# Linear attention followed by a top-two mixture of experts, by batch

A Trainium2 kernel in raw Bass, and a series of changes to it. Each change is traced through the code, then its result is given.

Each batch is normalised, passed through linear attention, added back into `x_sb`, normalised again and sent through a top-two mixture of experts. With `HW == 512` a batch is eight tiles of 128 tokens, handled as two halves of four. Every engine runs its own program; on the four compute engines it is the attention of batch 0 first, then a `Fori` loop whose `experts(b - 1, b)` mixes the expert work of one batch with the attention of the next, and at the end `experts(B - 1, None)`. In the expert part the tensor engine fills `h_ps`, the scalar engine writes `hidden`, the tensor engine sums into `y_ps`, the vector engine scales by `combine_all`, and gpsimd adds into `acc`. Named semaphores that only count up order the engines, and most waits give a total computed from `b`, `h` and `e`.

## The inputs

The reference program's inputs, by name, type and shape:

~~~text
L0_attn_x: float32 [4, 1024, 128]
L0_attn_wq: float32 [128, 128]
L0_attn_wk: float32 [128, 128]
L0_attn_wv: float32 [128, 128]
L0_attn_wo: float32 [128, 128]
L0_attn_bo: float32 [128]
L0_ffn_router_w: float32 [8, 128]
L0_ffn_w1: float32 [8, 256, 128]
L0_ffn_b1: float32 [8, 256]
L0_ffn_w2: float32 [8, 128, 256]
L0_ffn_b2: float32 [8, 128]
~~~

## The kernel

This version passes the check below.

~~~python
from contextlib import ExitStack
import concourse.bass as bass
from concourse import mybir
P = 128
F32 = mybir.dt.float32
F32R = mybir.dt.float32r
ALU = mybir.AluOpType
ACT = mybir.ActivationFunctionType
AX_X = mybir.AxisListType.X
ds = bass.ds
LN_EPS = 1e-5
DEN_EPS = 1e-6
BELOW_ALL = -3.0e38
def attention_moe_program(nc, x, wqT, wkvT, woT, bo, routerT, w1T, b1T, w2T, b2T, out):
    B, S, D = x.shape
    E = routerT.shape[1]
    F = w1T.shape[1] // E
    FC = F // P
    TPB = S // P
    HALF = TPB // 2
    NH = 16
    DH = D // NH
    HW = HALF * P
    assert D == P and HW == 512 and TPB * E <= P
    with ExitStack() as ctx:
        def sb(name, shape, dt=F32):
            return ctx.enter_context(nc.sbuf_tensor(name, shape, dt))
        def ps(name, shape):
            return ctx.enter_context(nc.psum_tensor(name, shape, F32))
        def sem(name):
            return ctx.enter_context(nc.semaphore(name))
        wq_sb = sb("wq_sb", [P, D])
        wkv_sb = sb("wkv_sb", [P, 2, D])
        wo_sb = sb("wo_sb", [P, D])
        bo_sb = sb("bo_sb", [P, D])
        router_sb = sb("router_sb", [P, E])
        w1_sb = sb("w1_sb", [P, E * F])
        w1_hi = sb("w1_hi", [P, E * F], F32R)
        w1_lo = sb("w1_lo", [P, E * F], F32R)
        b1_sb = sb("b1_sb", [P, E * FC])
        w2_sb = sb("w2_sb", [P, E * FC, D])
        b2_sb = sb("b2_sb", [P, E])
        ident = sb("ident", [P, P])
        head_mask = sb("head_mask", [P, P])
        head_cols = sb("head_cols", [P, NH])
        rank = sb("rank", [P, TPB, E])
        minus_half = sb("minus_half", [P, TPB])
        x_sb = sb("x_sb", [P, B * TPB * D])
        ln1_parts = sb("ln1_parts", [P, TPB, 6])
        ln1_mv = sb("ln1_mv", [P, TPB, 2])
        ln1_ve = sb("ln1_ve", [P, TPB])
        ln1_rstd = sb("ln1_rstd", [P, TPB])
        xn1 = sb("xn1", [P, TPB, D])
        xn1T = sb("xn1T", [P, 2, HW])
        exp_q = sb("exp_q", [P, 2, HW])
        qfT = sb("qfT", [P, 2, HW])
        exp_k = sb("exp_k", [P, 2, HW])
        kf = sb("kf", [P, TPB, D])
        v_ones = sb("v_ones", [P, TPB, D + 4])
        kv_heads = sb("kv_heads", [P, D])
        ksum_heads = sb("ksum_heads", [P, NH])
        den = sb("den", [P, TPB * NH])
        rden = sb("rden", [P, TPB, NH])
        att = sb("att", [P, TPB, D])
        attT = sb("attT", [P, 2, HW])
        ln2_parts = sb("ln2_parts", [P, TPB, 6])
        ln2_mv = sb("ln2_mv", [P, TPB, 2])
        ln2_ve = sb("ln2_ve", [P, TPB])
        ln2_rstd = sb("ln2_rstd", [P, TPB])
        xn2 = sb("xn2", [P, TPB, D])
        xn2T = sb("xn2T", [P, TPB * P])
        xn2_hi = sb("xn2_hi", [P, B * TPB * P], F32R)
        xn2_lo = sb("xn2_lo", [P, B * TPB * P], F32R)
        logits = sb("logits", [P, TPB, E])
        rt_a = sb("rt_a", [P, TPB, E])
        rt_b = sb("rt_b", [P, TPB, E])
        first = sb("first", [P, TPB, E])
        second = sb("second", [P, TPB, E])
        top1 = sb("top1", [P, TPB])
        top2 = sb("top2", [P, TPB])
        best = sb("best", [P, TPB])
        gap = sb("gap", [P, TPB])
        tanh_gap = sb("tanh_gap", [P, TPB])
        prob1 = sb("prob1", [P, TPB])
        prob2 = sb("prob2", [P, TPB])
        combine = sb("combine", [P, TPB, E])
        combineT = sb("combineT", [TPB * E, P])
        combine_all = sb("combine_all", [P, 2, E, HW])
        hidden = sb("hidden", [P, 2, FC, HW])
        scaled = sb("scaled", [P, 2, HW])
        acc = sb("acc", [P, 2, HW])
        combine_dram = nc.dram_tensor("combine_dram", [B * TPB * E, P], F32, kind="Internal").ap()
        work = [ps("work0", [P, 512]), ps("work1", [P, 512])]
        kv_ps = ps("kv_ps", [P, 512])
        h_ps = [[ps(f"h_ps{s}{c}", [P, 512]) for c in range(FC)] for s in range(2)]
        y_ps = ps("y_ps", [P, 512])
        den_ps = kv_ps[:, 256:256 + TPB * NH]
        logit_ps = kv_ps[:, 384:384 + TPB * E]
        combT_ps = kv_ps[0:TPB * E, 0:P]
        NAMES = """w_attn w_moe x_in consts zeros
            split passed
            ln1_parts_done ln1_mv_done ln1_ve_done ln1_rstd_done xn1_done xn1T_ps xn1T_done bo_added
            q_ps exp_q_done exp_q_min qf_done k_ps exp_k_done exp_k_min kf_done v_ps v_done
            kv_sum kv_done num_ps den_done rden_done att_done attT_ps attT_done x1_ps x1_done
            ln2_parts_done ln2_mv_done ln2_ve_done ln2_rstd_done xn2_done xn2T_ps xn2_hi_done xn2T_done xn2_lo_done
            logit_done route gap_done tanh_done combine_done combT_done combT_copied comb_stored comb_in0 comb_in1
            h_done gelu_done y_done scaled_done acc_done outT_done out_done out_stored""".split()
        s = {n: sem(n) for n in NAMES}
        def wait_apart(eng, name, value):
            eng.wait_ge(s[name], value)
            eng.sem_inc(s["passed"], 1)
        def token_cols(b, j, n):
            return ds((b * TPB + j) * P, n * P)
        x_dram = x.rearrange("b (p j) d -> b p (j d)", j=TPB)
        out_dram = out.rearrange("b (p j) d -> b p (j d)", j=TPB)
        def load_x(sp, b):
            if isinstance(b, int):
                src = x_dram[b]
            else:
                src = x_dram[ds(b, 1)].rearrange("o p n -> (o p) n")
            sp.dma_start(x_sb[:, token_cols(b, 0, TPB)], src).then_inc(s["x_in"], 16)
        def spread_combine(sp, b, half):
            src = combine_dram[ds(b * (TPB * E) + half * HALF * E, HALF * E), :]
            src = src.rearrange("(j e) p -> e j p", e=E)
            for e in range(E):
                sp.dma_start(combine_all[:, half, e, :].rearrange("q (j p) -> q j p", p=P),
                             src[e:e + 1].broadcast_to([P, HALF, P])).then_inc(s[f"comb_in{half}"], 16)
        def store_out(sp, b, half):
            sp.wait_ge(s["out_done"], b * 2 + half + 1)
            if isinstance(b, int):
                dst = out_dram[b][:, half * HALF * D:(half + 1) * HALF * D]
            else:
                dst = out_dram[ds(b, 1)].rearrange("o p n -> (o p) n")[:, half * HALF * D:(half + 1) * HALF * D]
            sp.dma_start(dst, x_sb[:, token_cols(b, half * HALF, HALF)]).then_inc(s["out_stored"], 16)
        def store_combine(sp, b):
            sp.wait_ge(s["combT_copied"], b + 1)
            sp.dma_start(combine_dram[ds(b * (TPB * E), TPB * E), :], combineT[:, :]).then_inc(s["comb_stored"], 16)
            sp.wait_ge(s["comb_stored"], b * 16 + 16)
        def dve_ln_stats(dve, b, which):
            src_cols = x_sb
            parts, mv = (ln1_parts, ln1_mv) if which == 1 else (ln2_parts, ln2_mv)
            for j in range(TPB):
                last = nc.vector.bn_stats(parts[:, j, :], src_cols[:, token_cols(b, j, 1)])
            last.then_inc(s[f"ln{which}_parts_done"], 1)
            wait_apart(dve, f"ln{which}_parts_done", b + 1)
            for j in range(TPB):
                last = nc.vector.bn_aggr(mv[:, j, :], parts[:, j, :])
            last.then_inc(s[f"ln{which}_mv_done"], 1)
        def pool_rstd(pool, b, which):
            mv, ve, rstd = (ln1_mv, ln1_ve, ln1_rstd) if which == 1 else (ln2_mv, ln2_ve, ln2_rstd)
            wait_apart(pool, f"ln{which}_mv_done", b + 1)
            nc.gpsimd.tensor_scalar(ve[:, :], mv[:, :, 1], LN_EPS, None, ALU.add).then_inc(s[f"ln{which}_ve_done"], 1)
            pool.wait_ge(s[f"ln{which}_ve_done"], b + 1)
            nc.gpsimd.tensor_tensor(rstd[:, :], ve[:, :], minus_half[:, :], ALU.pow).then_inc(s[f"ln{which}_rstd_done"], 1)
        def dve_ln_apply(dve, b, which):
            mv, rstd, xn, done = (ln1_mv, ln1_rstd, xn1, "xn1_done") if which == 1 else (ln2_mv, ln2_rstd, xn2, "xn2_done")
            dve.wait_ge(s[f"ln{which}_rstd_done"], b + 1)
            for j in range(TPB):
                last = nc.vector.tensor_scalar(xn[:, j, :], x_sb[:, token_cols(b, j, 1)], mv[:, j, 0:1], rstd[:, j:j + 1],
                                               ALU.subtract, ALU.mult)
                if j % HALF == HALF - 1:
                    last.then_inc(s[done], 1)
        def pe_transpose_half(dst, src, half):
            for j in range(HALF):
                last = nc.tensor.transpose(dst[:, j * P:(j + 1) * P], src[:, half * HALF + j, :], ident[:, :])
            return last
        class Pe:
            def __init__(self, pe, b):
                self.pe, self.b = pe, b
            def norm1_transposed(self, h):
                pe, b = self.pe, self.b
                pe.wait_ge(s["xn1_done"], b * 2 + h + 1)
                if not isinstance(b, int) or b > 0:
                    pe.wait_ge(s["xn2_lo_done"], b * 2 - 1 + h)
                    pe.wait_ge(s["xn2T_done"], b * 2 - 1 + h)
                pe_transpose_half(work[h], xn1, h).then_inc(s["xn1T_ps"], 1)
            def queries(self, h):
                pe, b = self.pe, self.b
                pe.wait_ge(s["xn1T_done"], b * 2 + h + 1)
                nc.tensor.matmul(work[h][:, :], wq_sb[:, :], xn1T[:, h, :], start=True, stop=True).then_inc(s["q_ps"], 1)
            def keys(self, h):
                pe, b = self.pe, self.b
                pe.wait_ge(s["qf_done"], b * 2 + h + 1)
                for j in range(HALF):
                    last = nc.tensor.matmul(work[h][:, j * P:(j + 1) * P], xn1T[:, h, j * P:(j + 1) * P], wkv_sb[:, 0, :],
                                            start=True, stop=True)
                last.then_inc(s["k_ps"], 1)
            def values(self, h):
                pe, b = self.pe, self.b
                pe.wait_ge(s["kf_done"], b * 2 + h + 1)
                for j in range(HALF):
                    last = nc.tensor.matmul(work[h][:, j * P:(j + 1) * P], xn1T[:, h, j * P:(j + 1) * P], wkv_sb[:, 1, :],
                                            start=True, stop=True)
                last.then_inc(s["v_ps"], 1)
            def kv_sums(self):
                pe, b = self.pe, self.b
                pe.wait_ge(s["v_done"], b * 2 + 2)
                if not isinstance(b, int) or b > 0:
                    pe.wait_ge(s["combT_copied"], b)
                for j in range(TPB):
                    last = nc.tensor.matmul(kv_ps[:, 0:D + 1], kf[:, j, :], v_ones[:, j, 0:D + 1],
                                            start=(j == 0), stop=(j == TPB - 1))
                last.then_inc(s["kv_sum"], 1)
            def numerators(self, h):
                pe, b = self.pe, self.b
                pe.wait_ge(s["kv_done"], b + 1)
                for j in range(HALF):
                    t = h * HALF + j
                    q = qfT[:, h, j * P:(j + 1) * P]
                    nc.tensor.matmul(den_ps[:, t * NH:(t + 1) * NH], q, ksum_heads[:, :], start=True, stop=True)
                    last = nc.tensor.matmul(work[h][:, j * P:(j + 1) * P], q, kv_heads[:, :], start=True, stop=True)
                last.then_inc(s["num_ps"], 1)
            def att_transposed(self, h):
                pe, b = self.pe, self.b
                pe.wait_ge(s["att_done"], b * 2 + h + 1)
                pe_transpose_half(work[h], att, h).then_inc(s["attT_ps"], 1)
            def out_projection(self, h):
                pe, b = self.pe, self.b
                pe.wait_ge(s["attT_done"], b * 2 + h + 1)
                for j in range(HALF):
                    last = nc.tensor.matmul(work[h][:, j * P:(j + 1) * P], attT[:, h, j * P:(j + 1) * P], wo_sb[:, :],
                                            start=True, stop=True)
                last.then_inc(s["x1_ps"], 1)
            def norm2_transposed(self, h):
                pe, b = self.pe, self.b
                pe.wait_ge(s["xn2_done"], b * 2 + h + 1)
                pe_transpose_half(work[h], xn2, h).then_inc(s["xn2T_ps"], 1)
            def router(self):
                pe, b = self.pe, self.b
                pe.wait_ge(s["xn2T_done"], b * 2 + 2)
                for t in range(TPB):
                    last = nc.tensor.matmul(logit_ps[:, t * E:(t + 1) * E], xn2T[:, t * P:(t + 1) * P], router_sb[:, :],
                                            start=True, stop=True)
                last.then_inc(s["logit_done"], 1)
            def combine_transposed(self):
                pe, b = self.pe, self.b
                wait_apart(pe, "combine_done", b + 1)
                nc.tensor.transpose(combT_ps, combine[:, :, :].rearrange("p j e -> p (j e)"), ident[:, :])\
                    .then_inc(s["combT_done"], 1)
        class Act:
            def __init__(self, act, b):
                self.act, self.b = act, b
            def norm1_copy(self, h):
                self.act.wait_ge(s["xn1T_ps"], self.b * 2 + h + 1)
                nc.scalar.activation(xn1T[:, h, :], work[h][:, :], ACT.Copy).then_inc(s["xn1T_done"], 1)
            def exp_queries(self, h):
                self.act.wait_ge(s["q_ps"], self.b * 2 + h + 1)
                nc.scalar.activation(exp_q[:, h, :], work[h][:, :], ACT.Exp).then_inc(s["exp_q_done"], 1)
            def exp_keys(self, h):
                self.act.wait_ge(s["k_ps"], self.b * 2 + h + 1)
                nc.scalar.activation(exp_k[:, h, :], work[h][:, :], ACT.Exp).then_inc(s["exp_k_done"], 1)
            def values_copy(self, h):
                self.act.wait_ge(s["v_ps"], self.b * 2 + h + 1)
                nc.scalar.activation(v_ones[:, h * HALF:(h + 1) * HALF, 0:D],
                                     work[h][:, :].rearrange("p (j d) -> p j d", d=D), ACT.Copy).then_inc(s["v_done"], 1)
            def att_copy(self, h):
                self.act.wait_ge(s["attT_ps"], self.b * 2 + h + 1)
                nc.scalar.activation(attT[:, h, :], work[h][:, :], ACT.Copy).then_inc(s["attT_done"], 1)
            def norm2_copies(self, h):
                self.act.wait_ge(s["xn2T_ps"], self.b * 2 + h + 1)
                nc.scalar.activation(xn2_hi[:, token_cols(self.b, h * HALF, HALF)], work[h][:, :], ACT.Copy)\
                    .then_inc(s["xn2_hi_done"], 1)
                nc.scalar.activation(xn2T[:, h * HW:(h + 1) * HW], work[h][:, :], ACT.Copy).then_inc(s["xn2T_done"], 1)
            def tanh(self):
                self.act.wait_ge(s["gap_done"], self.b + 1)
                nc.scalar.activation(tanh_gap[:, :], gap[:, :], ACT.Tanh, scale=0.5).then_inc(s["tanh_done"], 1)
            def combine_copy(self):
                self.act.wait_ge(s["combT_done"], self.b + 1)
                if not isinstance(self.b, int) or self.b > 0:
                    self.act.wait_ge(s["comb_stored"], self.b * 16)
                nc.scalar.activation(combineT[:, :], combT_ps, ACT.Copy).then_inc(s["combT_copied"], 1)
        def pool_clamp(pool, b, which, h):
            buf = exp_q if which == "q" else exp_k
            wait_apart(pool, f"exp_{which}_done", b * 2 + h + 1)
            nc.gpsimd.tensor_scalar(buf[:, h, :], buf[:, h, :], 1.0, None, ALU.min).then_inc(s[f"exp_{which}_min"], 1)
        def pool_add_bo(pool, b):
            pool.wait_ge(s["xn1_done"], b * 2 + 2)
            for j in range(TPB):
                cols = x_sb[:, token_cols(b, j, 1)]
                last = nc.gpsimd.tensor_tensor(cols, cols, bo_sb[:, :], ALU.add)
            last.then_inc(s["bo_added"], 1)
        def dve_features(dve, b, which, h):
            buf, dst, done = (exp_q, qfT[:, h, :], "qf_done") if which == "q" else (exp_k, kf[:, h * HALF:(h + 1) * HALF, :], "kf_done")
            dve.wait_ge(s[f"exp_{which}_min"], b * 2 + h + 1)
            src, e = work[h][:, :], buf[:, h, :]
            if which == "k":
                dst = dst.rearrange("p j d -> p (j d)")
            nc.vector.scalar_tensor_tensor(dst, src, 0.0, e, ALU.max, ALU.add).then_inc(s[done], 1)
        def dve_kv(dve, b):
            dve.wait_ge(s["kv_sum"], b + 1)
            nc.vector.tensor_tensor(kv_heads[:, :], kv_ps[:, 0:D], head_mask[:, :], ALU.mult)
            nc.vector.tensor_scalar(ksum_heads[:, :], head_cols[:, :], kv_ps[:, D:D + 1], None, ALU.mult).then_inc(s["kv_done"], 1)
        def dve_den(dve, b):
            dve.wait_ge(s["num_ps"], b * 2 + 2)
            nc.vector.tensor_scalar(den[:, :], den_ps, DEN_EPS, None, ALU.add).then_inc(s["den_done"], 1)
            dve.wait_ge(s["den_done"], b + 1)
            nc.vector.reciprocal(rden[:, :, :].rearrange("p j n -> p (j n)"), den[:, :]).then_inc(s["rden_done"], 1)
            dve.wait_ge(s["rden_done"], b + 1)
        def dve_att(dve, b, h):
            r = rden[:, h * HALF:(h + 1) * HALF, :].rearrange("p j n -> p (j n)").unsqueeze(2).broadcast_to([P, HALF * NH, DH])
            nc.vector.tensor_tensor(att[:, h * HALF:(h + 1) * HALF, :].rearrange("p j (n e) -> p (j n) e", e=DH),
                                    work[h][:, :].rearrange("p (m e) -> p m e", e=DH), r, ALU.mult).then_inc(s["att_done"], 1)
        def dve_x1(dve, b, h):
            dve.wait_ge(s["x1_ps"], b * 2 + h + 1)
            if h == 0:
                dve.wait_ge(s["bo_added"], b + 1)
            cols = x_sb[:, token_cols(b, h * HALF, HALF)]
            nc.vector.tensor_tensor(cols, work[h][:, :], cols, ALU.add).then_inc(s["x1_done"], 1)
        def dve_norm2_lo(dve, b, h):
            cols = token_cols(b, h * HALF, HALF)
            dve.wait_ge(s["xn2T_done"], b * 2 + h + 1)
            nc.vector.tensor_tensor(xn2_lo[:, cols], work[h][:, :], xn2_hi[:, cols].bitcast(F32), ALU.subtract)\
                .then_inc(s["xn2_lo_done"], 1)
        ROUTE = 14
        def dve_route(dve, b):
            count = [0]
            def landed(ins):
                count[0] += 1
                ins.then_inc(s["route"], 1)
                dve.wait_ge(s["route"], b * ROUTE + count[0])
            def over_experts(a):
                return a[:, :].unsqueeze(2).broadcast_to([P, TPB, E])
            V = nc.vector
            dve.wait_ge(s["logit_done"], b + 1)
            landed(V.tensor_copy(logits[:, :, :].rearrange("p j e -> p (j e)"), logit_ps))
            def choose(values, top, chosen):
                landed(V.reduce_max(top[:, :], values[:, :, :], AX_X))
                landed(V.tensor_tensor(rt_a[:, :, :], values[:, :, :], over_experts(top), ALU.is_equal))
                landed(V.tensor_tensor(rt_a[:, :, :], rt_a[:, :, :], rank[:, :, :], ALU.mult))
                landed(V.reduce_max(best[:, :], rt_a[:, :, :], AX_X))
                landed(V.tensor_tensor(chosen[:, :, :], rt_a[:, :, :], over_experts(best), ALU.is_equal))
            choose(logits, top1, first)
            landed(V.scalar_tensor_tensor(rt_b[:, :, :], first[:, :, :], BELOW_ALL, logits[:, :, :], ALU.mult, ALU.add))
            choose(rt_b, top2, second)
            V.tensor_tensor(gap[:, :], top1[:, :], top2[:, :], ALU.subtract).then_inc(s["gap_done"], 1)
            dve.wait_ge(s["tanh_done"], b + 1)
            V.tensor_scalar(prob1[:, :], tanh_gap[:, :], 0.5, 0.5, ALU.mult, ALU.add)
            landed(V.tensor_scalar(prob2[:, :], tanh_gap[:, :], -0.5, 0.5, ALU.mult, ALU.add))
            V.tensor_tensor(first[:, :, :], first[:, :, :], over_experts(prob1), ALU.mult)
            landed(V.tensor_tensor(second[:, :, :], second[:, :, :], over_experts(prob2), ALU.mult))
            V.tensor_tensor(combine[:, :, :], first[:, :, :], second[:, :, :], ALU.add).then_inc(s["combine_done"], 1)
            assert count[0] == ROUTE
        def pe_hidden(pe, b, h, e):
            n = (b * 2 + h) * E + e
            if e == 0:
                pe.wait_ge(s["xn2_lo_done"], b * 2 + h + 1)
            if h or e or not isinstance(b, int) or b:
                pe.wait_ge(s["gelu_done"], (n - 1) * FC)
            cols = token_cols(b, h * HALF, HALF)
            for c in range(FC):
                w = slice((e * FC + c) * P, (e * FC + c + 1) * P)
                dst = h_ps[e % 2][c][:, :]
                nc.tensor.matmul(dst, w1_hi[:, w], xn2_hi[:, cols], start=True, stop=False)
                nc.tensor.matmul(dst, w1_lo[:, w], xn2_hi[:, cols], start=False, stop=False)
                nc.tensor.matmul(dst, w1_hi[:, w], xn2_lo[:, cols], start=False, stop=True).then_inc(s["h_done"], 1)
        def act_gelu(act, b, h, e):
            n = (b * 2 + h) * E + e
            if h or e or not isinstance(b, int) or b:
                act.wait_ge(s["y_done"], n - 1)
            for c in range(FC):
                act.wait_ge(s["h_done"], n * FC + c + 1)
                i = e * FC + c
                nc.scalar.activation(hidden[:, e % 2, c, :], h_ps[e % 2][c][:, :], ACT.Gelu, bias=b1_sb[:, i:i + 1])\
                    .then_inc(s["gelu_done"], 1)
        def pe_output(pe, b, h, e):
            n = (b * 2 + h) * E + e
            pe.wait_ge(s["scaled_done"], n)
            if h == 1 and e == 1:
                pe.wait_ge(s["out_done"], b * 2 + 1)
            if h == 0 and e == 0:
                pe.wait_ge(s["out_done"], b * 2)
            for c in range(FC):
                pe.wait_ge(s["gelu_done"], n * FC + c + 1)
                last = nc.tensor.matmul(y_ps[:, :], w2_sb[:, e * FC + c, :], hidden[:, e % 2, c, :],
                                        start=(c == 0), stop=(c == FC - 1))
            last.then_inc(s["y_done"], 1)
        def dve_scale(dve, b, h, e):
            n = (b * 2 + h) * E + e
            dve.wait_ge(s["y_done"], n + 1)
            if e == 0:
                dve.wait_ge(s[f"comb_in{h}"], (b + 1) * E * 16)
            if e in (1, 2) and (h > 0 or not isinstance(b, int) or b > 0):
                dve.wait_ge(s["acc_done"], (b * 2 + h) * (E - 1))
            if e > 2:
                dve.wait_ge(s["acc_done"], (b * 2 + h) * (E - 1) + e - 2)
            dst = acc[:, h, :] if e == 0 else scaled[:, e % 2, :]
            nc.vector.scalar_tensor_tensor(dst, y_ps[:, :], b2_sb[:, e:e + 1], combine_all[:, h, e, :], ALU.add, ALU.mult)\
                .then_inc(s["scaled_done"], 1)
        def pool_sum(pool, b, h, e):
            if e == 0:
                return
            pool.wait_ge(s["scaled_done"], (b * 2 + h) * E + e + 1)
            if e > 1:
                pool.wait_ge(s["acc_done"], (b * 2 + h) * (E - 1) + e - 1)
            nc.gpsimd.tensor_tensor(acc[:, h, :], acc[:, h, :], scaled[:, e % 2, :], ALU.add).then_inc(s["acc_done"], 1)
        def pe_out_transposed(pe, b, h):
            pe.wait_ge(s["acc_done"], (b * 2 + h + 1) * (E - 1))
            pe.wait_ge(s["scaled_done"], (b * 2 + h + 1) * E + 1 - h)
            for j in range(HALF):
                last = nc.tensor.transpose(y_ps[:, j * P:(j + 1) * P], acc[:, h, j * P:(j + 1) * P], ident[:, :])
            last.then_inc(s["outT_done"], 1)
        def dve_out(dve, b, h):
            dve.wait_ge(s["outT_done"], b * 2 + h + 1)
            cols = x_sb[:, token_cols(b, h * HALF, HALF)]
            nc.vector.tensor_tensor(cols, y_ps[:, :], cols, ALU.add).then_inc(s["out_done"], 1)
        block = ctx.enter_context(nc.Block())
        @block.sync
        def _(sp):
            load_x(sp, 0)
            for dst, src in ((wq_sb[:, :], wqT), (wkv_sb[:, :, :].rearrange("p a d -> p (a d)"), wkvT), (wo_sb[:, :], woT),
                             (bo_sb[:, :], bo.rearrange("(o d) -> o d", o=1).broadcast_to([P, D])), (router_sb[:, :], routerT)):
                sp.dma_start(dst, src).then_inc(s["w_attn"], 16)
            sp.dma_start(w1_sb[:, :], w1T).then_inc(s["w_moe"], 16)
            for dst, src in ((b1_sb[:, :], b1T), (w2_sb[:, :, :].rearrange("p a d -> p (a d)"), w2T), (b2_sb[:, :], b2T)):
                sp.dma_start(dst, src).then_inc(s["w_moe"], 16)
            sp.wait_ge(s["x_in"], 16)
            load_x(sp, 1)
            store_combine(sp, 0)
            spread_combine(sp, 0, 0)
            spread_combine(sp, 0, 1)
            with sp.Fori(1, B - 1) as b:
                sp.wait_ge(s["x_in"], b * 16 + 16)
                load_x(sp, b + 1)
                store_combine(sp, b)
                for half in range(2):
                    sp.wait_ge(s["scaled_done"], ((b - 1) * 2 + half + 1) * E)
                    spread_combine(sp, b, half)
                    store_out(sp, b - 1, half)
            store_combine(sp, B - 1)
            for half in range(2):
                sp.wait_ge(s["scaled_done"], ((B - 2) * 2 + half + 1) * E)
                spread_combine(sp, B - 1, half)
                store_out(sp, B - 2, half)
            for half in range(2):
                store_out(sp, B - 1, half)
            sp.wait_ge(s["out_stored"], 2 * B * 16)
        @block.gpsimd
        def _(pool):
            g = nc.gpsimd
            g.memset(ident[:, :], 0.0)
            g.memset(head_mask[:, :], 1.0)
            g.memset(head_cols[:, :], 1.0)
            g.memset(minus_half[:, :], -0.5)
            for e in range(E):
                g.memset(rank[:, :, e], float(E - e))
            g.memset(v_ones[:, :, D:D + 1], 1.0).then_inc(s["zeros"], 1)
            pool.wait_ge(s["zeros"], 1)
            g.affine_select(out=ident[:, :], in_=ident[:, :], compare_op=ALU.not_equal, fill=1.0, base=0,
                            pattern=[[-1, P]], channel_multiplier=1)
            m = head_mask[:, :].rearrange("p (n e) -> p n e", e=DH)
            g.affine_select(out=m, in_=m, compare_op=ALU.is_ge, fill=0.0, base=0,
                            pattern=[[-DH, NH], [0, DH]], channel_multiplier=1)
            g.affine_select(out=head_cols[:, :], in_=head_cols[:, :], compare_op=ALU.is_ge, fill=0.0, base=0,
                            pattern=[[-DH, NH]], channel_multiplier=1).then_inc(s["zeros"], 1)
            pool.wait_ge(s["zeros"], 2)
            g.affine_select(out=m, in_=m, compare_op=ALU.is_ge, fill=0.0, base=DH - 1,
                            pattern=[[DH, NH], [0, DH]], channel_multiplier=-1)
            g.affine_select(out=head_cols[:, :], in_=head_cols[:, :], compare_op=ALU.is_ge, fill=0.0, base=DH - 1,
                            pattern=[[DH, NH]], channel_multiplier=-1).then_inc(s["consts"], 1)
            def experts(b_moe, b_att):
                for i in range(2 * E):
                    if b_att is not None:
                        if i == 0:
                            pool_rstd(pool, b_att, 1)
                        if i == 2:
                            pool_clamp(pool, b_att, "q", 0)
                            pool_clamp(pool, b_att, "q", 1)
                        if i == 4:
                            pool_clamp(pool, b_att, "k", 0)
                            pool_clamp(pool, b_att, "k", 1)
                        if i == 6:
                            pool_add_bo(pool, b_att)
                        if i == 9:
                            pool_rstd(pool, b_att, 2)
                    pool_sum(pool, b_moe, *divmod(i, E))
            pool.wait_ge(s["w_attn"], 80)
            pool_rstd(pool, 0, 1)
            for which in "qk":
                pool_clamp(pool, 0, which, 0)
                pool_clamp(pool, 0, which, 1)
            pool_add_bo(pool, 0)
            pool_rstd(pool, 0, 2)
            with pool.Fori(1, B) as b:
                experts(b - 1, b)
            experts(B - 1, None)
        @block.scalar
        def _(act):
            act.wait_ge(s["w_moe"], 64)
            nc.scalar.activation(w1_hi[:, :], w1_sb[:, :], ACT.Copy).then_inc(s["split"], 1)
            def experts(b_moe, b_att, more):
                a = Act(act, b_att)
                for i in range(2 * E):
                    if i + 1 < 2 * E:
                        act_gelu(act, b_moe, *divmod(i + 1, E))
                    elif more:
                        act_gelu(act, b_moe + 1, 0, 0)
                    if b_att is None:
                        continue
                    for h in range(2):
                        if i == 1:
                            a.norm1_copy(h)
                        if i == 2:
                            a.exp_queries(h)
                        if i == 4:
                            a.exp_keys(h)
                        if i == 5:
                            a.values_copy(h)
                        if i == 8:
                            a.att_copy(h)
                        if i == 10:
                            a.norm2_copies(h)
                    if i == 12:
                        a.tanh()
                    if i == 13:
                        a.combine_copy()
            a = Act(act, 0)
            for step in (a.norm1_copy, a.exp_queries, a.exp_keys, a.values_copy, a.att_copy, a.norm2_copies):
                step(0)
                step(1)
            a.tanh()
            a.combine_copy()
            act_gelu(act, 0, 0, 0)
            with act.Fori(1, B) as b:
                experts(b - 1, b, True)
            experts(B - 1, None, False)
        @block.vector
        def _(dve):
            def norm2_stats(b):
                wait_apart(dve, "x1_done", b * 2 + 2)
                dve_ln_stats(dve, b, 2)
            def experts(b_moe, b_att):
                for i in range(2 * E):
                    h, e = divmod(i, E)
                    dve_scale(dve, b_moe, h, e)
                    if h == 1 and e == 0:
                        dve_out(dve, b_moe, 0)
                    if b_att is None:
                        continue
                    if i == 0:
                        wait_apart(dve, "x_in", b_att * 16 + 16)
                        dve_ln_stats(dve, b_att, 1)
                        dve_ln_apply(dve, b_att, 1)
                    if i == 3:
                        dve_features(dve, b_att, "q", 0)
                        dve_features(dve, b_att, "q", 1)
                    if i == 4:
                        dve_features(dve, b_att, "k", 0)
                        dve_features(dve, b_att, "k", 1)
                    if i == 6:
                        dve_kv(dve, b_att)
                    if i == 7:
                        dve_den(dve, b_att)
                        dve_att(dve, b_att, 0)
                        dve_att(dve, b_att, 1)
                    if i == 8:
                        dve_x1(dve, b_att, 0)
                        dve_x1(dve, b_att, 1)
                    if i == 9:
                        norm2_stats(b_att)
                        dve_ln_apply(dve, b_att, 2)
                    if i == 10:
                        dve_norm2_lo(dve, b_att, 0)
                        dve_norm2_lo(dve, b_att, 1)
                    if i == 11:
                        dve_route(dve, b_att)
                dve_out(dve, b_moe, 1)
            dve.wait_ge(s["consts"], 1)
            dve.wait_ge(s["x_in"], 16)
            dve_ln_stats(dve, 0, 1)
            dve_ln_apply(dve, 0, 1)
            dve.wait_ge(s["split"], 1)
            nc.vector.tensor_tensor(w1_lo[:, :], w1_sb[:, :], w1_hi[:, :].bitcast(F32), ALU.subtract).then_inc(s["split"], 1)
            for which in "qk":
                dve_features(dve, 0, which, 0)
                dve_features(dve, 0, which, 1)
            dve_kv(dve, 0)
            dve_den(dve, 0)
            dve_att(dve, 0, 0)
            dve_att(dve, 0, 1)
            dve_x1(dve, 0, 0)
            dve_x1(dve, 0, 1)
            norm2_stats(0)
            dve_ln_apply(dve, 0, 2)
            dve_norm2_lo(dve, 0, 0)
            dve_norm2_lo(dve, 0, 1)
            dve_route(dve, 0)
            with dve.Fori(1, B) as b:
                experts(b - 1, b)
            experts(B - 1, None)
        @block.tensor
        def _(pe):
            def experts(b_moe, b_att, more):
                a = Pe(pe, b_att)
                for i in range(2 * E):
                    h, e = divmod(i, E)
                    if i + 1 < 2 * E:
                        pe_hidden(pe, b_moe, *divmod(i + 1, E))
                    elif more:
                        pe_hidden(pe, b_moe + 1, 0, 0)
                    if b_att is not None:
                        for g in range(2):
                            if i == 4:
                                a.keys(g)
                            if i == 7:
                                a.numerators(g)
                            if i == 8:
                                a.att_transposed(g)
                        if i == 13:
                            a.combine_transposed()
                    pe_output(pe, b_moe, h, e)
                    if h == 1 and e == 0:
                        pe_out_transposed(pe, b_moe, 0)
                    if b_att is not None:
                        for g in range(2):
                            if i == 1:
                                a.norm1_transposed(g)
                            if i == 2:
                                a.queries(g)
                            if i == 5:
                                a.values(g)
                            if i == 8:
                                a.out_projection(g)
                            if i == 10:
                                a.norm2_transposed(g)
                        if i == 6:
                            a.kv_sums()
                        if i == 11:
                            a.router()
                pe_out_transposed(pe, b_moe, 1)
            pe.wait_ge(s["consts"], 1)
            pe.wait_ge(s["w_attn"], 80)
            a = Pe(pe, 0)
            for step in (a.norm1_transposed, a.queries, a.keys, a.values):
                step(0)
                step(1)
            a.kv_sums()
            for step in (a.numerators, a.att_transposed, a.out_projection, a.norm2_transposed):
                step(0)
                step(1)
            a.router()
            a.combine_transposed()
            pe.wait_ge(s["w_moe"], 64)
            pe.wait_ge(s["split"], 2)
            pe_hidden(pe, 0, 0, 0)
            with pe.Fori(1, B) as b:
                experts(b - 1, b, True)
            experts(B - 1, None, False)
def kernel(L0_attn_x, L0_attn_wq, L0_attn_wk, L0_attn_wv, L0_attn_wo, L0_attn_bo,
           L0_ffn_router_w, L0_ffn_w1, L0_ffn_b1, L0_ffn_w2, L0_ffn_b2):
    import numpy as np
    import concourse.bacc as bacc
    from concourse.bass_utils import run_bass_kernel_spmd
    def c(a):
        return np.ascontiguousarray(a)
    x = np.asarray(L0_attn_x)
    E, F, D = L0_ffn_w1.shape
    FC = F // P
    arrays = {
        "x": c(x),
        "wqT": c(np.asarray(L0_attn_wq).T),
        "wkvT": c(np.concatenate([np.asarray(L0_attn_wk).T, np.asarray(L0_attn_wv).T], axis=1)),
        "woT": c(np.asarray(L0_attn_wo).T),
        "bo": c(L0_attn_bo),
        "routerT": c(np.asarray(L0_ffn_router_w).T),
        "w1T": c(np.asarray(L0_ffn_w1).transpose(2, 0, 1).reshape(D, E * F)),
        "b1T": c(np.asarray(L0_ffn_b1).reshape(E, FC, P).transpose(2, 0, 1).reshape(P, E * FC)),
        "w2T": c(np.asarray(L0_ffn_w2).reshape(E, D, FC, P).transpose(3, 0, 2, 1).reshape(P, E * FC * D)),
        "b2T": c(np.asarray(L0_ffn_b2).T),
    }
    nc = bacc.Bacc("TRN2", target_bir_lowering=False, num_devices=1)
    args = [nc.dram_tensor(f"in_{n}", a.shape, mybir.dt.from_np(a.dtype), kind="ExternalInput").ap()
            for n, a in arrays.items()]
    out = nc.dram_tensor("out", x.shape, F32, kind="ExternalOutput").ap()
    attention_moe_program(nc, *args, out)
    r = run_bass_kernel_spmd(nc, [{f"in_{n}": a for n, a in arrays.items()}], core_ids=[0])
    return r.results[0]["out"]
~~~

## The check

Each version is built for the chip and then run in the instruction-level simulator with its race detector on. The run must end, and the outputs must be finite and agree with the reference within bounds. A version can fail by a data race (a PSUM bank conflict among them), a semaphore race, a deadlock, NaN or inf, wrong values, a read of memory that it has not written, or a refusal by the build. The simulator fills memory that was never written with NaN and refuses most reads of bytes that still belong to an earlier tile.

## Change 1, to the kernel above

~~~diff
--- before.py
+++ after.py
@@ -142,13 +142,13 @@
             for j in range(TPB):
                 last = nc.vector.bn_stats(parts[:, j, :], src_cols[:, token_cols(b, j, 1)])
             last.then_inc(s[f"ln{which}_parts_done"], 1)
-            wait_apart(dve, f"ln{which}_parts_done", b + 1)
+            dve.wait_ge(s[f"ln{which}_parts_done"], b + 1)
             for j in range(TPB):
                 last = nc.vector.bn_aggr(mv[:, j, :], parts[:, j, :])
             last.then_inc(s[f"ln{which}_mv_done"], 1)
         def pool_rstd(pool, b, which):
             mv, ve, rstd = (ln1_mv, ln1_ve, ln1_rstd) if which == 1 else (ln2_mv, ln2_ve, ln2_rstd)
-            wait_apart(pool, f"ln{which}_mv_done", b + 1)
+            pool.wait_ge(s[f"ln{which}_mv_done"], b + 1)
             nc.gpsimd.tensor_scalar(ve[:, :], mv[:, :, 1], LN_EPS, None, ALU.add).then_inc(s[f"ln{which}_ve_done"], 1)
             pool.wait_ge(s[f"ln{which}_ve_done"], b + 1)
             nc.gpsimd.tensor_tensor(rstd[:, :], ve[:, :], minus_half[:, :], ALU.pow).then_inc(s[f"ln{which}_rstd_done"], 1)
~~~

The change replaces `wait_apart` with a plain `wait_ge` on the same semaphore and value in `dve_ln_stats` and `pool_rstd`, so those two places no longer increment `passed`. Two things are to be checked: whether `bn_aggr` reads `parts` only after every `bn_stats` write of that batch has landed, and whether the first `tensor_scalar` in `pool_rstd` reads `mv` only after the last `bn_aggr` has landed.

`dve_ln_stats` issues eight `bn_stats`, one for each `j` of `TPB`, and the eighth carries the increment of `ln{which}_parts_done`. That semaphore gains one per batch and reaches `b + 1` with the eighth of batch `b`. The Trainium skill, page "VectorE: DVE Perf Modes", says that a semaphore, or one intervening vector instruction, removes the stale read between consecutive vector instructions. The eighth result has the wait in front of `bn_aggr`, and its completion stands for the seven earlier ones of the same engine too, so `parts` is complete when it is read.

The eighth `bn_aggr` increments `ln{which}_mv_done`, again once per batch. The vector queue is strict FIFO, so that completion stands for all eight columns of `mv`. The pool wait for `b + 1` precedes the `tensor_scalar` that reads `mv[:, :, 1]`, and the read follows all eight writes.

`passed` occurs in `NAMES` and in the `sem_inc` of `wait_apart`, where it is only counted up. Fewer increments of it move no wait.

Verdict: it passes the check.

Result: the version passed the check.

## Change 2, to the kernel above

This one passes the check and is taken as given; a later change starts from it.

~~~diff
--- before.py
+++ after.py
@@ -106,6 +106,9 @@
             logit_done route gap_done tanh_done combine_done combT_done combT_copied comb_stored comb_in0 comb_in1
             h_done gelu_done y_done scaled_done acc_done outT_done out_done out_stored""".split()
         s = {n: sem(n) for n in NAMES}
+        FROM_ONE = ("gelu_done", "y_done", "scaled_done", "acc_done", "out_done")
+        def counted(eng, name, n):
+            eng.wait_ge(s[name], n + 1)
         def wait_apart(eng, name, value):
             eng.wait_ge(s[name], value)
             eng.sem_inc(s["passed"], 1)
~~~

## Change 3, on top of change 2

~~~diff
--- before.py
+++ after.py
@@ -129,7 +129,7 @@
                 sp.dma_start(combine_all[:, half, e, :].rearrange("q (j p) -> q j p", p=P),
                              src[e:e + 1].broadcast_to([P, HALF, P])).then_inc(s[f"comb_in{half}"], 16)
         def store_out(sp, b, half):
-            sp.wait_ge(s["out_done"], b * 2 + half + 1)
+            counted(sp, "out_done", b * 2 + half + 1)
             if isinstance(b, int):
                 dst = out_dram[b][:, half * HALF * D:(half + 1) * HALF * D]
             else:
@@ -348,7 +348,7 @@
             if e == 0:
                 pe.wait_ge(s["xn2_lo_done"], b * 2 + h + 1)
             if h or e or not isinstance(b, int) or b:
-                pe.wait_ge(s["gelu_done"], (n - 1) * FC)
+                counted(pe, "gelu_done", (n - 1) * FC)
             cols = token_cols(b, h * HALF, HALF)
             for c in range(FC):
                 w = slice((e * FC + c) * P, (e * FC + c + 1) * P)
@@ -359,7 +359,7 @@
         def act_gelu(act, b, h, e):
             n = (b * 2 + h) * E + e
             if h or e or not isinstance(b, int) or b:
-                act.wait_ge(s["y_done"], n - 1)
+                counted(act, "y_done", n - 1)
             for c in range(FC):
                 act.wait_ge(s["h_done"], n * FC + c + 1)
                 i = e * FC + c
@@ -367,38 +367,38 @@
                     .then_inc(s["gelu_done"], 1)
         def pe_output(pe, b, h, e):
             n = (b * 2 + h) * E + e
-            pe.wait_ge(s["scaled_done"], n)
+            counted(pe, "scaled_done", n)
             if h == 1 and e == 1:
-                pe.wait_ge(s["out_done"], b * 2 + 1)
+                counted(pe, "out_done", b * 2 + 1)
             if h == 0 and e == 0:
-                pe.wait_ge(s["out_done"], b * 2)
+                counted(pe, "out_done", b * 2)
             for c in range(FC):
-                pe.wait_ge(s["gelu_done"], n * FC + c + 1)
+                counted(pe, "gelu_done", n * FC + c + 1)
                 last = nc.tensor.matmul(y_ps[:, :], w2_sb[:, e * FC + c, :], hidden[:, e % 2, c, :],
                                         start=(c == 0), stop=(c == FC - 1))
             last.then_inc(s["y_done"], 1)
         def dve_scale(dve, b, h, e):
             n = (b * 2 + h) * E + e
-            dve.wait_ge(s["y_done"], n + 1)
+            counted(dve, "y_done", n + 1)
             if e == 0:
                 dve.wait_ge(s[f"comb_in{h}"], (b + 1) * E * 16)
             if e in (1, 2) and (h > 0 or not isinstance(b, int) or b > 0):
-                dve.wait_ge(s["acc_done"], (b * 2 + h) * (E - 1))
+                counted(dve, "acc_done", (b * 2 + h) * (E - 1))
             if e > 2:
-                dve.wait_ge(s["acc_done"], (b * 2 + h) * (E - 1) + e - 2)
+                counted(dve, "acc_done", (b * 2 + h) * (E - 1) + e - 2)
             dst = acc[:, h, :] if e == 0 else scaled[:, e % 2, :]
             nc.vector.scalar_tensor_tensor(dst, y_ps[:, :], b2_sb[:, e:e + 1], combine_all[:, h, e, :], ALU.add, ALU.mult)\
                 .then_inc(s["scaled_done"], 1)
         def pool_sum(pool, b, h, e):
             if e == 0:
                 return
-            pool.wait_ge(s["scaled_done"], (b * 2 + h) * E + e + 1)
+            counted(pool, "scaled_done", (b * 2 + h) * E + e + 1)
             if e > 1:
-                pool.wait_ge(s["acc_done"], (b * 2 + h) * (E - 1) + e - 1)
+                counted(pool, "acc_done", (b * 2 + h) * (E - 1) + e - 1)
             nc.gpsimd.tensor_tensor(acc[:, h, :], acc[:, h, :], scaled[:, e % 2, :], ALU.add).then_inc(s["acc_done"], 1)
         def pe_out_transposed(pe, b, h):
-            pe.wait_ge(s["acc_done"], (b * 2 + h + 1) * (E - 1))
-            pe.wait_ge(s["scaled_done"], (b * 2 + h + 1) * E + 1 - h)
+            counted(pe, "acc_done", (b * 2 + h + 1) * (E - 1))
+            counted(pe, "scaled_done", (b * 2 + h + 1) * E + 1 - h)
             for j in range(HALF):
                 last = nc.tensor.transpose(y_ps[:, j * P:(j + 1) * P], acc[:, h, j * P:(j + 1) * P], ident[:, :])
             last.then_inc(s["outT_done"], 1)
@@ -426,12 +426,12 @@
                 load_x(sp, b + 1)
                 store_combine(sp, b)
                 for half in range(2):
-                    sp.wait_ge(s["scaled_done"], ((b - 1) * 2 + half + 1) * E)
+                    counted(sp, "scaled_done", ((b - 1) * 2 + half + 1) * E)
                     spread_combine(sp, b, half)
                     store_out(sp, b - 1, half)
             store_combine(sp, B - 1)
             for half in range(2):
-                sp.wait_ge(s["scaled_done"], ((B - 2) * 2 + half + 1) * E)
+                counted(sp, "scaled_done", ((B - 2) * 2 + half + 1) * E)
                 spread_combine(sp, B - 1, half)
                 store_out(sp, B - 2, half)
             for half in range(2):
@@ -440,6 +440,7 @@
         @block.gpsimd
         def _(pool):
             g = nc.gpsimd
+            pool.sem_inc(s["acc_done"], 1)
             g.memset(ident[:, :], 0.0)
             g.memset(head_mask[:, :], 1.0)
             g.memset(head_cols[:, :], 1.0)
@@ -488,6 +489,7 @@
             experts(B - 1, None)
         @block.scalar
         def _(act):
+            act.sem_inc(s["gelu_done"], 1)
             act.wait_ge(s["w_moe"], 64)
             nc.scalar.activation(w1_hi[:, :], w1_sb[:, :], ACT.Copy).then_inc(s["split"], 1)
             def experts(b_moe, b_att, more):
@@ -567,6 +569,8 @@
                     if i == 11:
                         dve_route(dve, b_att)
                 dve_out(dve, b_moe, 1)
+            dve.sem_inc(s["scaled_done"], 1)
+            dve.sem_inc(s["out_done"], 1)
             dve.wait_ge(s["consts"], 1)
             dve.wait_ge(s["x_in"], 16)
             dve_ln_stats(dve, 0, 1)
@@ -630,6 +634,7 @@
                         if i == 11:
                             a.router()
                 pe_out_transposed(pe, b_moe, 1)
+            pe.sem_inc(s["y_done"], 1)
             pe.wait_ge(s["consts"], 1)
             pe.wait_ge(s["w_attn"], 80)
             a = Pe(pe, 0)
~~~

The change raises `gelu_done`, `y_done`, `scaled_done`, `acc_done` and `out_done` by one at the start of an engine's program and routes waits on them through `counted`, which adds one. Two things are to be checked: whether every wait on these five semaphores, inside and outside the loops, carries the added one, and whether each starting `sem_inc` is issued once, by the engine that makes that semaphore's other increments.

The program waits on `out_done` in three places, `gelu_done` in two, `y_done` in two, `scaled_done` in five and `acc_done` in four. All 16 now go through `counted`, the two `scaled_done` waits of the sync engine among them, one inside its `Fori` and one behind it. With the count and the value both one higher, `c + 1 >= v + 1` holds exactly when `c >= v`, so every wait stands for the same finished work as in the version it starts from.

Each `sem_inc` stands at the top level of its engine's program, ahead of that engine's `Fori`, and runs once. gpsimd raises `acc_done`, which `pool_sum` increments; the scalar engine `gelu_done`, as `act_gelu` does; the vector engine `scaled_done` and `out_done`, as `dve_scale` and `dve_out` do; the tensor engine `y_done`, as `pe_output` does.

Waits whose value was 0, such as `out_done` with `b * 2` at batch 0, now need 1. The starting `sem_inc` supplies it and sits behind no wait, so no circle forms.

Verdict: it passes the check.

Result: the version passed the check.

## Change 4, on top of change 3

~~~diff
--- before.py
+++ after.py
@@ -431,7 +431,7 @@
                     store_out(sp, b - 1, half)
             store_combine(sp, B - 1)
             for half in range(2):
-                counted(sp, "scaled_done", ((B - 2) * 2 + half + 1) * E)
+                sp.wait_ge(s["scaled_done"], ((B - 2) * 2 + half + 1) * E)
                 spread_combine(sp, B - 1, half)
                 store_out(sp, B - 2, half)
             for half in range(2):
~~~

The change makes the sync engine's `scaled_done` wait after its loop a plain `wait_ge` on the given value, in place of `counted`. Two things are to be checked: whether `spread_combine` for `B - 1` overwrites `combine_all` only after the last `dve_scale` of that half of `B - 2` has read it, and whether each `scaled_done` wait accounts for the vector engine's starting `sem_inc`.

`spread_combine` for `B - 1` and half 1 rewrites `combine_all[:, 1, e, :]` for every `e`. The last reader of the old contents is `dve_scale` of batch `B - 2` with `h` 1 and `e` equal to `E - 1`. It is the scale numbered `(B - 1) * 2 * E`, counted from one, and that product is the value in the plain wait. `dve.sem_inc(s["scaled_done"], 1)` has already added one, so the wait passes with one scale fewer done. The last scale can still be reading when the DMA for `e` equal to `E - 1` writes its slice.

The other four waits on `scaled_done` add the one; this wait does not. The neighbouring waits leave the gap open. `store_combine(sp, B - 1)` reaches back to `dve_route` at `i == 11`, and `store_out` of half 0 to `dve_out` at `h == 1 and e == 0`, both ahead of the scale at `i` equal to `2 * E - 1`. The write to `combine_all` races with that read, and the scale can take the weights of the wrong batch.

Verdict: it fails with a data race.

Result: the version failed with a data race.

~~~text
RaceCondition: Single-core race (core 0)
WRITE(combine_all) without proper synchronization with prior op READ(combine_all) which is DVE instruction #374, but this WRITE is only synchronized with DVE instructions through #373. The current op is SDMA packets on HWDGE queue of SP (qSPDynamicHW) engines 0,1,2,3,4,5,6,7,8,9,10,11,12,13,14,15 (#85 on engine 0).
[cut]
~~~

## Change 5, to the kernel above

~~~diff
--- before.py
+++ after.py
@@ -437,6 +437,7 @@
         @block.gpsimd
         def _(pool):
             g = nc.gpsimd
+            pool.sem_inc(s["acc_done"], 1)
             g.memset(ident[:, :], 0.0)
             g.memset(head_mask[:, :], 1.0)
             g.memset(head_cols[:, :], 1.0)
@@ -485,6 +486,7 @@
             experts(B - 1, None)
         @block.scalar
         def _(act):
+            act.sem_inc(s["gelu_done"], 1)
             act.wait_ge(s["w_moe"], 64)
             nc.scalar.activation(w1_hi[:, :], w1_sb[:, :], ACT.Copy).then_inc(s["split"], 1)
             def experts(b_moe, b_att, more):
~~~

The change adds one starting `sem_inc` of `acc_done` on the gpsimd engine and one of `gelu_done` on the scalar engine. Two things are to be checked: whether `gelu_done` waits in `pe_hidden` and `pe_output` pass only after the activations they stand for have landed, and whether `acc_done` waits in `dve_scale`, `pool_sum` and `pe_out_transposed` pass only after the sums they stand for have landed.

In the first trip of the tensor engine's loop `b_moe` is 0, and `pe_output` with `n` 0 and `c` 0 waits for `gelu_done` to reach 1. `act.sem_inc(s["gelu_done"], 1)` has supplied that 1 before any Gelu, and the waits on `scaled_done` and `out_done` ask for 0. The matmul may therefore read `hidden[:, 0, 0, :]` at once. The first Gelu writes those bytes after `h_done` reaches 1, which orders it behind the tensor program no further than the third `pe_hidden` matmul, an earlier instruction than the read. Write and read of `hidden` are unordered, a data race, and the product can use unwritten data. `pe_hidden` at `n` 2 is short by one Gelu too, but comes later.

`acc_done` is also one high: `dve_scale` with `e > 2` can overwrite `scaled` one sum early, and `pe_out_transposed` can pass with one sum missing. That fault is met second. Each sum needs a scale, the first scale needs `y_done` at 1, and with `FC` above 1 that needs the `c` 1 matmul, whose wait for 2 includes the racing Gelu.

Verdict: it fails with a data race.

Result: the version failed with a data race.

~~~text
RaceCondition: Single-core race (core 0)
WRITE(hidden) without proper synchronization with prior op READ(hidden) which is PE instruction #96, but this WRITE is only synchronized with PE instructions through #86.
Prior Instruction I-1684 :  PE Matmult wait:S[gelu_done]>=R[PE_tmp_1681] out=[dt.float32@y_ps_set:[[512, 128], [1, 512]]] in=[dt.float32@hidden_set:[[2048, 128], [1, 512]], dt.float32@w2_sb_set:[[2048, 128], [1, 128]]] start_tensor_calc=True stop_tensor_calc=False tile_size=(128, 128) tile_position=(0, 0) 
Current Instruction I-618 : ACT Activation wait:S[h_done]>=1 out=[dt.float32@hidden_set:[[2048, 128], [1, 512]]] in=[dt.float32@h_ps00_set:[[512, 128], [1, 512]], dt.float32@b1_sb_set:[[16, 128], [1, 1]], 1, 0] func=ActivationFunctionType.Gelu  update:S[gelu_done]++1
Prior Instruction Traceback:
  File 
~~~
